# A change to a kernel

A Trainium2 kernel in raw Bass. Each change is traced through the code before it is run; then its result is given, and at the end why.

## The inputs

The reference program's inputs, by name, type and shape:

~~~text
x: float32 [4, 192, 128, 128]
L0_conv_temperature: float32 [4, 1, 1]
L0_conv_qkv_w: float32 [576, 192, 1, 1, 1]
L0_conv_qkv_dw_w: float32 [576, 1, 3, 3, 3]
L0_conv_proj_w: float32 [192, 192, 1, 1, 1]
L0_conv_fc_w: float32 [9, 12, 1, 1, 1]
L0_conv_fc_b: float32 [9]
L0_conv_dep_w: float32 [192, 9, 3, 3, 3]
L0_conv_dep_b: float32 [192]
L0_conv_gate_w1: float32 [96, 192, 1, 1]
L0_conv_gate_b1: float32 [96]
L0_conv_gate_w2: float32 [1, 96, 1, 1]
L0_conv_gate_b2: float32 [1]
L1_conv_Wk: float32 [192, 192]
L1_conv_Wv: float32 [192, 192]
L1_conv_Wr: float32 [192, 192]
L1_conv_Wo: float32 [192, 192]
L1_conv_ln_g: float32 [192]
L1_conv_ln_b: float32 [192]
L1_conv_w_decay: float32 [192]
L1_conv_u: float32 [192]
~~~

## The kernel

This version passes the check below. Parts that the changes do not touch are left out, as marked.

~~~python
import concourse.bass as bass
from concourse import mybir
from contextlib import ExitStack
F = mybir.dt.float32
ALU = mybir.AluOpType
ACT = mybir.ActivationFunctionType
AX = mybir.AxisListType
B, C, H, W = 4, 192, 128, 128
HW = H * W
HEADS, CPG = 4, 48
C3 = 3 * C
G3 = 3 * HEADS
GROUPS = 32
CG = C // GROUPS
HALF = C // 2
ROW = C3 * W
PAD_IMG = (H + 2) * ROW
GN_EPS = 1e-5
LN_EPS = 1e-5
def wait(engine, sem, value):
    if isinstance(value, int) and value <= 0:
        return
    engine.wait_ge(sem, value)
def own_wait(engine, passed):
    engine.sem_inc(passed, 1)
class Stage:
    def __init__(self, nc, name):
        self.nc, self.name, self.ctx, self.sems = nc, name, ExitStack(), []
    def __enter__(self):
        return self
    def __exit__(self, *e):
        self.ctx.close()
        self.nc.clear_and_free_semaphores(self.sems)
        self.nc.all_engine_barrier()
    def sb(self, name, shape):
        return self.ctx.enter_context(self.nc.sbuf_tensor(f"{self.name}_{name}", shape, F))
    def ps(self, name, shape):
        return self.ctx.enter_context(self.nc.psum_tensor(f"{self.name}_{name}", shape, F))
    def sem(self, name):
        self.sems.append(self.nc.alloc_semaphore(f"{self.name}_{name}"))
# ... lines 41 to 46 stand in the diff
    NL = PER // LOAD
    xg = x.rearrange("b (g c) h w -> (b g) (c h w)", g=GROUPS)
    with Stage(nc, "gs") as st:
        xt = st.sb("xt", [128, 2, LOAD])
# ... lines 51 to 56 stand in the diff
        @block.sync
        def _(sp):
            for n in range(2):
                sp.dma_start(xt[:, n, :], xg[:, n * LOAD:(n + 1) * LOAD]).then_inc(loaded[n], 16)
            with sp.Fori(1, NL // 2) as i:
# ... lines 62 to 69 stand in the diff
            with dve.Fori(0, NL // 2) as i:
                for h in range(2):
                    dve.wait_ge(loaded[h], 16 * i + 16)
                    for k in range(LOAD // BN):
                        last = nc.vector.bn_stats(bn[:, bass.ds((2 * i + h) * (LOAD // BN * 6) + 6 * k, 6)],
                                                  xt[:, h, k * BN:(k + 1) * BN])
                    last.then_inc(reduced, 1)
            dve.wait_ge(reduced, NL)
            nc.vector.bn_aggr(mv[:, :], bn[:, :]).then_inc(aggregated, 1)
            dve.wait_ge(aggregated, 1)
            nc.vector.tensor_scalar(out[:, 1:2], mv[:, 1:2], GN_EPS, None, ALU.add).then_inc(aggregated, 1)
            dve.wait_ge(rooted, 1)
# ... lines 82 to 87 stand in the diff
            nc.scalar.activation(mv[:, 1:2], out[:, 1:2], ACT.Sqrt).then_inc(rooted, 1)
def by_row(ap):
    return ap.rearrange("p (r w) -> p r w", w=W)
def pointwise(nc, x, stat0, w1t, gate_b1, w2t, gate_b2, u, gate_sums):
    M, NM = 112, 6
# ... lines 93 to 238 stand in the diff
    NG = CQK // GC
    BL = 256
    CP = CQK // 96
    VC = 64
    NV = C // VC
    VR = 16
    NR = H // 2 // VR
    S = NV * NR
    NZD = 2 * B
    assert B * S == NG and NR % 2 == 0
    uv = u.rearrange("c b (h w) -> h (c b) w", w=W)
    with Stage(nc, "dw") as st:
        wsm = st.sb("wsm", [96, CP, 9])
        wv = st.sb("wv", [128, NV, 9])
        band = st.sb("band", [96, CP, 3, BL])
        zero = st.sb("zero", [128, ROW // 128])
        it = st.sb("it", [128, 2, GC * B, W + 2])
        tt = st.sb("tt", [128, 2, GC * 3, H])
        ot = st.sb("ot", [128, 2, GC, B * W])
        vi = st.sb("vi", [128, 2, VR + 2, W + 2])
        vo = st.sb("vo", [128, 2, VR, W])
        po = [st.ps(f"p{c}", [128, B * W]) for c in range(GC)]
        wl, cleared, placed, bands_stored, zeros_stored, padded = map(
            st.sem, ("wl", "cleared", "placed", "bands_stored", "zeros_stored", "padded"))
        v_weights, passed = st.sem("v_weights"), st.sem("passed")
        loaded = [st.sem(f"loaded{h}") for h in range(2)]
        stored = [st.sem(f"stored{h}") for h in range(2)]
        v_loaded = [st.sem(f"v_loaded{h}") for h in range(2)]
        v_stored = [st.sem(f"v_stored{h}") for h in range(2)]
        product, by_act, tapped = map(st.sem, ("product", "by_act", "tapped"))
        block = st.block()
        def load(sp, n, h):
            for k in range(4):
                sp.dma_start(it[:, h, k * GC:(k + 1) * GC, 1:W + 1],
                             uv[:, bass.ds(n * (GC * B) + k * GC, GC), :]).then_inc(loaded[h], 16)
            rows = bands[bass.ds(n * (GC * 3), GC * 3), :]
            src = bass.AP(rows.tensor, rows.offset, [[1, H], [BL, GC * 3], [1, H]])
            sp.dma_start(tt[:, h, :, :], src).then_inc(loaded[h], 16)
        def store(sp, n, h):
            sp.wait_ge(by_act, GC * (n + 2))
            for b in range(B):
                img = d[b, ROW:ROW + C3 * HW].rearrange("(c h w) -> h c w", h=H, w=W)
                sp.dma_start(img[:, bass.ds(n * GC, GC), :], ot[:, h, :, b * W:(b + 1) * W]).then_inc(stored[h], 16)
        def v_loads(k):
            return sum(2 + (r % NR in (0, NR - 1)) for r in k)
        def load_v(sp, b, k):
            g, r = divmod(k, NR)
            c0 = CQK + VC * g
            for half in range(2):
                lo = H // 2 * half + VR * r - 1
                first, last = max(lo, 0), min(lo + VR + 2, H)
                part = slice(VC * half, VC * half + VC)
                src = u[c0:c0 + VC, b, first * W:last * W].rearrange("c (h w) -> c h w", w=W)
                sp.dma_start(vi[part, k % 2, first - lo:last - lo, 1:W + 1], src).then_inc(v_loaded[k % 2], 16)
                if last - first < VR + 2:
                    slot = 0 if lo < 0 else VR + 1
                    sp.dma_start(vi[part, k % 2, slot, 1:W + 1],
                                 d[0, 0:VC * W].rearrange("(p w) -> p w", w=W)).then_inc(v_loaded[k % 2], 16)
# ... lines 297 to 305 left out
        def _(sp):
# ... lines 307 to 320 left out
            for h in range(2):
                sp.sem_inc(stored[h], 1)
                sp.sem_inc(v_stored[h], 1)
                load_v(sp, 0, h)
                load(sp, h, h)
            def turns(b, last):
                for k in range(S):
                    n, h = S * b + k, k % 2
                    sp.wait_ge(product, GC * (n + 1))
# ... lines 330 to 332 left out
                    own_wait(sp, passed)
# ... lines 334 to 340 left out
            for h in range(2):
                sp.wait_ge(stored[h], 16 * B * (NG // 2) + 1)
# ... lines 343 to 350 left out
        def _(pe):
            with pe.Fori(0, NG // 2) as i:
                for h in range(2):
                    n = 2 * i + h
                    pe.wait_ge(loaded[h], 80 * i + 80)
                    for c in range(GC):
                        pe.wait_ge(by_act, GC * n + c + 1)
                        for dx in range(3):
                            mm = nc.tensor.matmul(po[c][:, :].rearrange("p (b w) -> p b w", b=B),
# ... lines 360 to 362 left out
                        mm.then_inc(product, 1)
        @block.scalar
        def _(act):
            act.sem_inc(by_act, GC)
            with act.Fori(0, NG // 2) as i:
                for h in range(2):
                    n = 2 * i + h
                    act.wait_ge(stored[h], 16 * B * i + 1)
                    for c in range(GC):
                        act.wait_ge(product, GC * n + c + 1)
                        nc.scalar.activation(ot[:, h, c, :], po[c][:, :], ACT.Copy).then_inc(by_act, 1)
        @block.vector
        def _(dve):
# ... lines 376 to 383 left out
            with dve.Fori(0, B) as b:
                for k in range(S):
# ... lines 386 to 388 left out
                    for tap in range(9):
                        dy, dx = divmod(tap, 3)
                        top = VR + 1 - dy
                        rows = slice(top, top - VR if top >= VR else None, -1)
                        src, w = vi[:, h, rows, dx:dx + W], wv[:, g, tap:tap + 1]
                        if tap == 0:
                            nc.vector.tensor_scalar(vo[:, h], src, w, None, ALU.mult).then_inc(tapped, 1)
                        else:
                            dve.wait_ge(tapped, 9 * n + tap)
                            nc.vector.scalar_tensor_tensor(vo[:, h], src, w, vo[:, h], ALU.mult, ALU.add).then_inc(tapped, 1)
def image(d, b):
    return d[b, ROW:ROW + C3 * HW].rearrange("(c t) -> c t", t=HW)
def gram_scores(nc, d, temperature, attn_d):
    QK, NI, E = 2 * CPG, B * HEADS, 24
    NE = QK // E
    with Stage(nc, "gr") as st:
# ... lines 405 to 418 left out
        loaded = [st.sem(f"loaded{h}") for h in range(2)]
        consts, vectors, product, normed, squared, reduced, copied, rooted, scored, small, stored = map(
# ... lines 421 to 448 left out
        def _(pe):
            pe.wait_ge(consts, 3)
            with pe.Fori(0, B) as b:
                for hd in range(HEADS):
# ... lines 453 to 456 left out
                    for w in range(W):
                        p = 64 * (w % 2)
                        mm = nc.tensor.matmul(pg[h][p:p + CPG, :], qk[:, h, 0:CPG, w], qk[:, h, CPG:QK, w],
# ... lines 460 to 517 left out
def branch_conv(nc, d, fcb, branch_w, branch_b, attn_d, rank_d, t):
    RIN, ROUT = 10, 8
    Q, S = 30, 32
    FLAG, TOP, LOW = Q, Q + 1, S + Q
    NB = H // ROUT
    JJ = C // CPG
    CQ = CPG // 4
    NBANK = 6
# ... lines 526 to 528 left out
    with Stage(nc, "bc") as st:
# ... lines 530 to 538 left out
        xt = st.sb("xt", [128, 2, CQ, 2 * W])
# ... lines 540 to 546 left out
        wl, consts, spread, rprod, rmade, flagged, tied, al, cmp, rank_stored = map(
            st.sem, ("wl", "consts", "spread", "rprod", "rmade", "flagged", "tied", "al", "cmp", "rank_stored"))
        p_loaded = [st.sem(f"p_loaded{h}") for h in range(2)]
        stored = [st.sem(f"stored{h}") for h in range(2)]
        product, added, turned, passed = map(st.sem, ("product", "added", "turned", "passed"))
        block = st.block()
        NL = 12
        def load(sp, i, b):
            for q in range(2):
                for part in range(3):
                    for quad in (q, q + 2):
                        lo = Q * quad
                        r = lo // G3 + part
                        first, last = max(lo, r * G3), min(lo + Q, (r + 1) * G3)
                        row = d[b, bass.ds((ROUT * i + r) * ROW, ROW)].rearrange("(k w n) -> w k n", k=NW, w=S)
                        c0 = (first - r * G3) * CPG
                        sp.dma_start(xp[S * quad:S * quad + S, b % 2, :, first - lo:last - lo, :].rearrange("p k s c -> p k (s c)"),
                                     row[:, :, c0:c0 + (last - first) * CPG]).then_inc(p_loaded[b % 2], 16)
# ... lines 565 to 637 left out
        def _(pe):
# ... lines 639 to 644 left out
            with pe.Fori(0, NB) as i:
                for h in range(2):
                    pe.wait_ge(turned, B * i + 2 * h + 2)
                    for q in range(CQ):
                        pe.wait_ge(added, 2 * CQ * i + CQ * h + q + 1)
                        for dx in range(3):
                            for c4 in range(4):
                                c = 4 * q + c4
                                mm = nc.tensor.matmul(po[q % NBANK][32 * c4:32 * c4 + 32, :, :],
                                                      wc[:, c, dx, :, :].rearrange("p j r -> p (j r)"),
                                                      z[:, h, c, :, dx:dx + W], start=dx == 0, stop=dx == 2,
                                                      skip_group_check=True)
                        mm.then_inc(product, 1)
        @block.vector
        def _(dve):
# ... lines 660 to 672 left out
            for n in range(9):
# ... lines 674 to 676 left out
                src = pr[n % 2][:, :].rearrange("p (c j a) -> p c j a", j=JJ, a=1).to_broadcast([128, CPG, JJ, ROUT])
# ... lines 678 to 732 left out
def attention_weights(nc, attn_d, rank_d, gate_sums, projt, pt_d):
    NI = B * HEADS
    NS = gate_sums.shape[1]
    with Stage(nc, "aw") as st:
# ... lines 737 to 749 left out
        loaded, step, kb, product, copied, expd, stored = map(
            st.sem, ("loaded", "step", "kb", "product", "copied", "expd", "stored"))
# ... lines 752 to 763 left out
        def _(dve):
# ... lines 765 to 783 left out
            nc.vector.tensor_tensor(e[:, :, :], e[:, :, :], sm[:, :].rearrange("p (n a) -> p n a", a=1).to_broadcast([CPG, NI, CPG]),
                                    ALU.mult).then_inc(step, 1)
            for n in range(NI):
                dve.wait_ge(product, n + 1)
# ... lines 788 to 794 left out
        def _(pe):
# ... lines 796 to 798 left out
            for n in range(NI):
                wait(pe, copied, n - 1)
                nc.tensor.matmul(po[n % 2][:, :], e[:, n, :], pj[:, n % HEADS, :], start=True, stop=True).then_inc(product, 1)
def apply_attention(nc, x, d, t, pt_d, x1, stat1):
    T, SUB = 1024, 512
    NJ = HW // T
    NS = HW // SUB
    NLT = C // 16
    with Stage(nc, "ap") as st:
# ... lines 808 to 810 left out
        xt = st.sb("xt", [HALF, 2, 2, T])
# ... lines 812 to 819 left out
        weights, passed = st.sem("weights"), st.sem("passed")
        loaded = [st.sem(f"loaded{h}") for h in range(2)]
        t_loaded = [st.sem(f"t_loaded{h}") for h in range(2)]
        stored = [st.sem(f"stored{h}") for h in range(2)]
        joined = st.sem("joined")
        product, added, consts, step, avg, rooted, s_stored, counted = map(
            st.sem, ("product", "added", "consts", "step", "avg", "rooted", "s_stored", "counted"))
        block = st.block()
        xv = x.rearrange("b (m p) h w -> b p m (h w)", m=2)
        tv = t.rearrange("j g (p r) (q b w) -> b (j g) q p r w", r=8, b=2, w=W)
        x1v = x1.rearrange("b (m p) t -> b p m t", m=2)
        def load(sp, j, b):
            v = image(d, b)[2 * C:3 * C, bass.ds(j * T, T)].rearrange("(k p) t -> p k t", k=2)
            sp.dma_start(vt[:, b % 2, :, :], v).then_inc(loaded[b % 2], 16)
            sp.dma_start(xt[:, b % 2, :, :], xv[b, :, :, bass.ds(j * T, T)]).then_inc(loaded[b % 2], 16)
        def load_t(act, j, b):
            for q in range(C // 16):
                m, p = divmod(16 * q, HALF)
                src = tv[b % 2, bass.ds(2 * j + b // 2, 1), q].rearrange("a p r w -> (a p) r w")
                act.dma_start(tt[p:p + 16, b % 2, m, :].rearrange("p (r w) -> p r w", w=W), src).then_inc(t_loaded[b % 2], 16)
        @block.sync
        def _(sp):
            for b in range(B):
                sp.dma_start(pw[:, b, :, :], pt_d[b].rearrange("(k p) o -> p k o", k=2)).then_inc(weights, 16)
            for h in range(2):
                sp.sem_inc(stored[h], 1)
            load(sp, 0, 0)
            load(sp, 0, 1)
            def turn(j, last):
                for b in range(B):
                    if not (last and b >= 2):
                        sp.wait_ge(added, 4 * (4 * j + b + 2))
                        own_wait(sp, passed)
                        load(sp, j if b < 2 else j + 1, (b + 2) % B)
                    sp.wait_ge(added, 4 * (4 * j + b + 2))
                    own_wait(sp, passed)
                    sp.dma_start(x1v[b, :, :, bass.ds(j * T, T)], xo[:, b % 2, :, :]).then_inc(stored[b % 2], 16)
# ... lines 857 to 863 left out
            for h in range(2):
                sp.wait_ge(stored[h], 16 * 2 * NJ + 1)
        @block.tensor
        def _(pe):
            pe.wait_ge(weights, 16 * B)
            with pe.Fori(0, NJ) as j:
                for b in range(B):
                    n = 4 * j + b
                    pe.wait_ge(loaded[b % 2], 32 * (2 * j + b // 2 + 1))
                    for q in range(2):
                        for m in range(2):
                            pe.wait_ge(joined, 4 * n + 2 * q + m + 1)
                            for k in range(2):
                                mm = nc.tensor.matmul(po[2 * q + m][:, :], pw[:, b, k, m * HALF:(m + 1) * HALF],
                                                      vt[:, b % 2, k, q * SUB:(q + 1) * SUB], start=k == 0, stop=k == 1)
                            mm.then_inc(product, 1)
# ... lines 880 to 884 left out
        def _(pool):
            nc.gpsimd.memset(grp[:, :, :], 1.0 / CG).then_inc(consts, 1)
            pool.wait_ge(consts, 1)
            nc.gpsimd.affine_select(out=grp[:, :, :], in_=grp[:, :, :], compare_op=ALU.is_ge, fill=0.0, base=0,
                                    pattern=[[-CG, HALF // CG], [0, CG]], channel_multiplier=1).then_inc(consts, 1)
            pool.wait_ge(consts, 2)
            nc.gpsimd.affine_select(out=grp[:, :, :], in_=grp[:, :, :], compare_op=ALU.is_ge, fill=0.0, base=CG - 1,
                                    pattern=[[CG, HALF // CG], [0, CG]], channel_multiplier=-1).then_inc(consts, 2)
        @block.vector
        def _(dve):
            dve.sem_inc(added, 4)
            dve.sem_inc(joined, 4)
            with dve.Fori(0, NJ) as j:
                for b in range(B):
                    n = 4 * j + b
                    dve.wait_ge(loaded[b % 2], 32 * (2 * j + b // 2 + 1))
                    dve.wait_ge(t_loaded[b % 2], 16 * NLT * (2 * j + b // 2 + 1))
                    dve.wait_ge(stored[b % 2], 16 * (2 * j + b // 2) + 1)
                    for q in range(2):
                        for m in range(2):
                            cols = slice(q * SUB, (q + 1) * SUB)
                            dve.wait_ge(product, 4 * n + 2 * q + m + 1)
                            nc.vector.tensor_tensor(xo[:, b % 2, m, cols], po[2 * q + m][:, :], tt[:, b % 2, m, cols],
                                                    ALU.add).then_inc(joined, 1)
                    for q in range(2):
                        for m in range(2):
                            cols = slice(q * SUB, (q + 1) * SUB)
                            dve.wait_ge(joined, 4 * n + 2 * q + m + 5)
                            nc.vector.tensor_tensor(xo[:, b % 2, m, cols], xo[:, b % 2, m, cols], xt[:, b % 2, m, cols],
                                                    ALU.add).then_inc(added, 1)
                    dve.wait_ge(added, 4 * (n + 2))
                    for q in range(2):
                        for m in range(2):
                            last = nc.vector.bn_stats(bn[:, 2 * b + m, bass.ds(12 * j + 6 * q, 6)],
                                                      xo[:, b % 2, m, q * SUB:(q + 1) * SUB])
                    last.then_inc(counted, 1)
            dve.wait_ge(counted, B * NJ)
# ... lines 922 to 925 left out
            nc.vector.tensor_tensor(sq[:, :, 1], mv[:, :, 0], mv[:, :, 0], ALU.mult)
            nc.vector.tensor_copy(sq[:, :, 0], mv[:, :, 0]).then_inc(step, 1)
            dve.wait_ge(step, 2)
            nc.vector.tensor_tensor(sq[:, :, 1], sq[:, :, 1], mv[:, :, 1], ALU.add).then_inc(step, 1)
# ... lines 930 to 932 left out
            dve.wait_ge(avg, 2)
            nc.vector.tensor_tensor(sq[:, :, 0], mv[:, :, 0], mv[:, :, 0], ALU.mult).then_inc(avg, 1)
            dve.wait_ge(avg, 3)
            nc.vector.scalar_tensor_tensor(sq[:, :, 1], mv[:, :, 1], GN_EPS, sq[:, :, 0], ALU.add, ALU.subtract).then_inc(avg, 1)
            dve.wait_ge(rooted, 1)
            nc.vector.reciprocal(ss[:, :, 0], sq[:, :, 0]).then_inc(step, 1)
            dve.wait_ge(step, 4)
            nc.vector.scalar_tensor_tensor(ss[:, :, 1], mv[:, :, 0], -1.0, ss[:, :, 0], ALU.mult, ALU.mult).then_inc(step, 1)
        @block.scalar
        def _(act):
            load_t(act, 0, 0)
            load_t(act, 0, 1)
            def turn(j, last):
                for b in range(B):
                    if not (last and b >= 2):
                        act.wait_ge(joined, 4 * (4 * j + b + 2))
                        own_wait(act, passed)
                        load_t(act, j if b < 2 else j + 1, (b + 2) % B)
            with act.Fori(0, NJ - 1) as j:
                turn(j, False)
            turn(NJ - 1, True)
            act.wait_ge(avg, 4)
# ... lines 955 to 979 stand in the diff
def load_weight(sp, w, wt, sem):
    for at in (WA, WB):
        sp.dma_start(w[:, at:at + LO], wt[0:LO, 0:LO]).then_inc(sem, 16)
    for p in (0, 64):
        sp.dma_start(w[p:p + 64, WX:WX + LO], wt[LO:C, 0:LO]).then_inc(sem, 16)
    for at in (WC, WE):
        sp.dma_start(w[:, at:at + 64], wt[0:LO, LO:C]).then_inc(sem, 16)
    for p in (0, 64):
        sp.dma_start(w[p:p + 64, WD + p:WD + p + 64], wt[LO:C, LO:C]).then_inc(sem, 16)
def project(nc, out, w, src, begin=True):
    mm = nc.tensor.matmul
    mm(out[:, 0, :], w[:, WA:WA + LO], src[:, 0, :], start=begin, stop=False, skip_group_check=True)
    mm(out[:, 2, :], w[:, WB:WB + LO], src[:, 2, :], start=begin, stop=False, skip_group_check=True)
    mm(out[:, 1, :], w[:, WD:WN], src[:, 1, :], start=begin, stop=False, skip_group_check=True)
    mm(out[:, 0, :], w[0:64, WX:WX + LO], src[0:64, 1, :], start=False, stop=True, skip_group_check=True)
    mm(out[:, 2, :], w[64:128, WX:WX + LO], src[64:128, 1, :], start=False, stop=True, skip_group_check=True)
    mm(out[0:64, 1, :], w[:, WC:WC + 64], src[:, 0, :], start=False, stop=True, skip_group_check=True)
    return mm(out[64:128, 1, :], w[:, WE:WE + 64], src[:, 2, :], start=False, stop=True, skip_group_check=True)
def scale_weight(nc, w, column, sem):
    for lo, hi, tile in W_PARTS:
        nc.vector.tensor_scalar(w[:, lo:hi], w[:, lo:hi], column[:, tile, 0:1], None, ALU.mult).then_inc(sem, 1)
def flat(ap):
    return ap.rearrange("p a t -> p (a t)")
def rows_of(ten, n):
    return ten[bass.ds(n, 1)].rearrange("a p t -> (a p) t")
# ... lines 1005 to 1014 left out
def wkv_backward(nc, pair, x1, stat1, wkt, wvt, decay, bonus, b_d, bv_d, y_d, mx_d):
    with Stage(nc, f"wb{pair}") as st:
        wk = st.sb("wk", [128, WN])
        wv = st.sb("wv", [128, WN])
        sc = st.sb("sc", [128, 3, 2])
# ... lines 1020 to 1024 left out
        xt = st.sb("xt", [128, 2, 3, CH])
# ... lines 1026 to 1042 left out
        pb = [st.ps(f"pb{k}", [1, 192]) for k in range(2)]
        cleared, vectors, weights, scaled, biased, consts, expd, passed = map(
            st.sem, ("cleared", "vectors", "weights", "scaled", "biased", "consts", "expd", "passed"))
        NV = 16 * 12
        loaded = [st.sem(f"loaded{h}") for h in range(2)]
# ... lines 1048 to 1059 left out
        def _(sp):
# ... lines 1061 to 1066 left out
            def step(n, h, t):
                if has(n):
                    wait(sp, v_done, n - 1)
                    own_wait(sp, passed)
                    tile_loads(sp, xt[:, h], x1, pair, bass.ds(chunk(n) * CH, CH), loaded[h])
                if has(n, 2):
                    c = chunk(n - 2)
                    sp.wait_ge(b_done, n - 1)
                    own_wait(sp, passed)
                    sp.dma_start(rows_of(b_d, c), flat(bl[:, h])).then_inc(b_stored[h], 16)
                    sp.wait_ge(bv_done, n - 1)
                    own_wait(sp, passed)
                    sp.dma_start(rows_of(bv_d, c), flat(bvl[:, h])).then_inc(bv_stored[h], 16)
                if has(n, 4):
                    sp.wait_ge(y_done, n - 3)
                    own_wait(sp, passed)
# ... lines 1083 to 1092 left out
        def _(pe):
            mm = nc.tensor.matmul
            pe.wait_ge(vectors, NV)
            pe.wait_ge(weights, 16 * 2 * LOADS_W)
            rows = ((0, 0, WA, 128, 0, 0, 128), (0, 1, WX, 128, 0, 0, 64), (0, 0, WC, 64, 128, 0, 128), (0, 1, WD, 64, 128, 0, 64),
# ... lines 1098 to 1102 left out
            pe.wait_ge(scaled, 12)
            pe.wait_ge(biased, 2)
            def step(n, h, t):
                if not has(n):
                    return
                pe.wait_ge(loaded[h], 64 * (t + 1))
                wait(pe, b_done, n)
                project(nc, pk, wk, xt[:, h]).then_inc(k_done, 1)
# ... lines 1111 to 1113 left out
                project(nc, pv, wv, xt[:, h], begin=False).then_inc(v_done, 1)
# ... lines 1115 to 1157 left out
        def _(dve):
# ... lines 1159 to 1168 left out
            rows = vrow[:, :, :].rearrange("p a t -> p (a t)")
# ... lines 1170 to 1236 left out
def wkv_forward(nc, pair, x1, stat1, wrt, wot, decay, bonus, ln_g, ln_b, b_d, bv_d, y_d, mx_d, out):
    with Stage(nc, f"wf{pair}") as st:
# ... lines 1239 to 1243 left out
        sc = st.sb("sc", [128, 3, 2])
# ... lines 1245 to 1253 left out
        xt = st.sb("xt", [128, 2, 3, CH])
# ... lines 1255 to 1259 left out
        sg = st.sb("sg", [128, 2, 3, CH])
# ... lines 1261 to 1281 left out
        cleared, ones_made, vectors, weights, scaled, consts, expd, folded, means, passed = map(
            st.sem, ("cleared", "ones_made", "vectors", "weights", "scaled", "consts", "expd", "folded", "means", "passed"))
        x_loaded, b_loaded, bv_loaded, y_loaded, r_loaded, stored = (
# ... lines 1285 to 1332 left out
        def _(pe):
            mm = nc.tensor.matmul
# ... lines 1335 to 1343 left out
            mm(pq[:, LO:LO + 64], one[0:64, :], wo[0:64, WD:WD + 64], start=False, stop=True,
               skip_group_check=True).then_inc(means, 1)
# ... lines 1346 to 1373 left out
        def _(act):
# ... lines 1375 to 1383 left out
            def step(n, h, t):
# ... lines 1385 to 1412 left out
                if has(n, 1):
# ... lines 1414 to 1419 left out
                    nc.scalar.activation(flat(sg[:, g]), flat(sg[:, g]), ACT.Ln, bias=onev[:, 0:1]).then_inc(lsg_done, 1)
                    act.wait_ge(lsg_done, n)
                    nc.scalar.activation(flat(sg[:, g]), flat(sg[:, g]), ACT.Exp, scale=-1.0).then_inc(sg_done, 1)
                if has(n, 2):
                    act.wait_ge(var_done, n - 1)
                    nc.scalar.activation(lv[:, :], var[:, :], ACT.Ln, bias=eps[:, 0:1]).then_inc(lv_done, 1)
# ... lines 1426 to 1432 left out
                if has(n, 3):
                    act.wait_ge(o_done, n - 2)
                    wait(act, stored[g], 64 * (t + h - 2))
# ... lines 1436 to 1440 left out
        def _(pool):
# ... lines 1442 to 1449 left out
            for k in range(2):
                pool.wait_ge(ones_made, k + 2)
                nc.gpsimd.memset(oneb[64 * k:64 * k + 64, 64 * k:64 * k + 64], 1.0 / C).then_inc(ones_made, 1)
            def step(n, h, t):
                if has(n):
# ... lines 1455 to 1457 left out
                    own_wait(pool, passed)
# ... lines 1459 to 1463 left out
        def _(dve):
# ... lines 1465 to 1471 left out
            nc.vector.tensor_scalar(nrb[:, :], pr[:, :, 0], -1.0, None, ALU.mult).then_inc(folded, 1)
            scale_weight(nc, wr, sc, scaled)
            scale_weight(nc, wo, lg, scaled)
            dve.wait_ge(scaled, 12)
# ... lines 1476 to 1481 left out
            def step(n, h, t):
                g = 1 - h
                if has(n):
                    wait(dve, d_done, n)
                    own_wait(dve, passed)
# ... lines 1487 to 1492 left out
                if has(n, 1):
                    dve.wait_ge(er_done, n)
                    nc.vector.tensor_scalar(flat(sg[:, g]), flat(sg[:, g]), 2.0 ** 60, None, ALU.min).then_inc(cl_done, 1)
# ... lines 1496 to 1504 left out
                if has(n, 1):
# ... lines 1506 to 1509 left out
                    for tile in range(3):
                        last = nc.vector.scalar_tensor_tensor(num[:, tile, :], bvf[:, g, tile, :], eu[:, tile, :],
                                                              pp[:, g, tile, 0:CH], ALU.mult, ALU.add)
# ... lines 1513 to 1518 left out
                if has(n, 1):
                    dve.wait_ge(rc_done, n)
                    dve.wait_ge(num_done, n)
                    nc.vector.tensor_tensor(flat(rc[:, :, :]), flat(num[:, :, :]), flat(rc[:, :, :]), ALU.mult).then_inc(yf_done, 1)
# ... lines 1523 to 1525 left out
                    nc.vector.tensor_tensor(flat(num[:, :, :]), flat(rc[:, :, :]), flat(yb[:, g]), ALU.add).then_inc(hs_done, 1)
                    dve.wait_ge(hs_done, n)
                    dve.wait_ge(sg_done, n)
                    wait(dve, o_done, n - 2)
                    nc.vector.tensor_tensor(flat(hh[:, g]), flat(num[:, :, :]), flat(sg[:, g]), ALU.mult).then_inc(h_done, 1)
                if has(n, 2):
                    dve.wait_ge(rs_done, n - 1)
                    nc.vector.tensor_tensor(flat(hh[:, h]), flat(hh[:, h]), flat(rs[:, :, :]), ALU.mult).then_inc(hn_done, 1)
            def carry(m, h):
                g = 1 - h
                dve.wait_ge(f_done, m + 1)
                if isinstance(m, int) and m == 0:
                    nc.vector.memset(qq[:, h, :, 0:1], 0.0)
                    nc.vector.memset(pp[:, h, :, 0:1], 0.0).then_inc(carried, 1)
                else:
                    dve.wait_ge(num_done, m)
                    nc.vector.tensor_tensor(qq[:, h, :, 0], qq[:, g, :, CH], fac[:, h, 0, :], ALU.mult)
                    nc.vector.tensor_tensor(pp[:, h, :, 0], pp[:, g, :, CH], fac[:, h, 0, :], ALU.mult).then_inc(carried, 1)
                dve.wait_ge(carried, m + 1)
            def scans(h, sums, term):
                for tile in range(3):
                    last = nc.vector.tensor_tensor_scan(sums[:, h, tile, 1:CH + 1], ew[:, tile, :].to_broadcast([128, CH]),
                                                        term[:, h, tile, :], sums[:, h, tile, 0:1], ALU.mult, ALU.add)
                return last
            wkv_steps(dve, step)
# ... lines 1551 to 1557 stand in the diff
    d = scratch("d", (B, PAD_IMG))
    attn_d = scratch("attn_d", (B * HEADS * CPG, CPG))
    rank_d = scratch("rank_d", (B * HEADS * CPG, CPG))
    t = scratch("t", (H // 8, 2, 128, 2 * C * W // 16))
    pt_d = scratch("pt_d", (B, C, C))
    x1 = scratch("x1", (B, C, HW))
    stat1 = scratch("stat1", (B, C, 2))
    b_d = scratch("b_d", (NCH, 128, 3 * CH))
    bv_d = scratch("bv_d", (NCH, 128, 3 * CH))
    y_d = scratch("y_d", (NCH, 128, 3 * CH))
    mx_d = scratch("mx_d", (128, NCH, 3))
    x = io["x"]
    group_stats(nc, x, stat0)
    pointwise(nc, x, stat0, io["w1t"], io["gate_b1"], io["gate_w2t"], io["gate_b2"], u, gate_sums)
    depthwise(nc, u, io["qkv_dw_w"], bands, d)
    gram_scores(nc, d, io["temperature"], attn_d)
    branch_conv(nc, d, io["fcb"], io["branch_w"], io["branch_b"], attn_d, rank_d, t)
    attention_weights(nc, attn_d, rank_d, gate_sums, io["projt"], pt_d)
    apply_attention(nc, x, d, t, pt_d, x1, stat1)
    o = out.rearrange("b c h w -> b c (h w)")
    for pair in range(B // 2):
        wkv_backward(nc, pair, x1, stat1, io["wkt"], io["wvt"], io["w_decay"], io["u"], b_d, bv_d, y_d, mx_d)
        wkv_forward(nc, pair, x1, stat1, io["wrt"], io["wot"], io["w_decay"], io["u"], io["ln_g"], io["ln_b"],
                    b_d, bv_d, y_d, mx_d, o)
def kernel(**inputs):
# ... lines 1583 to 1587 left out
    qkv_w = f("L0_conv_qkv_w").reshape(C3, C)
    gate_w1 = f("L0_conv_gate_w1").reshape(HALF, C)
    fc_w = f("L0_conv_fc_w").reshape(9, G3)
    arrays = {
        "x": f("x"),
        "w1t": np.concatenate([gate_w1.T, qkv_w.T], axis=1),
        "gate_b1": f("L0_conv_gate_b1"),
        "gate_w2t": f("L0_conv_gate_w2").reshape(1, HALF).T,
        "gate_b2": f("L0_conv_gate_b2"),
# ... lines 1597 to 1620 left out
~~~

## The check

Each version is built for the chip and then run in the instruction-level simulator with its race detector on. The run must end, and the outputs must be finite and agree with the reference within bounds. A version can fail by a data race, a semaphore race, a deadlock, NaN or inf, wrong values, a read of memory that it has not written, or a refusal by the build. The simulator fills memory that was never written with NaN and refuses most reads of bytes that still belong to an earlier tile. The race detector takes semaphore waits and drains, with what follows from them, as order. Queue order serves between TensorE's matmuls and transposes, except in the row-tile case below; on another engine it does not order a compute instruction's write after an earlier compute instruction's read, whatever the distance. It also counts as data races, when nothing orders them, two engines on one PSUM bank and 32-partition quadrant, reads included; two matmuls from different row tiles of one tiling mode into one bank and quadrant; and two Pool instructions in which different Q7 cores both read or both write the same 16 partitions, the cores being counted from each operand's start partition. A wait on an engine's compute instruction covers its earlier compute instructions. Most reads of SBUF or PSUM bytes last written under another tensor's name are refused, padding included.

## Change 1, to the kernel above

~~~diff
--- before.py
+++ after.py
@@ -41,6 +41,19 @@
         return self.sems[-1]
     def block(self):
         return self.ctx.enter_context(self.nc.Block())
+LO = 128
+def tile_loads(sp, dst, x1, pair, tok, sem):
+    b0, b1 = 2 * pair, 2 * pair + 1
+    sp.dma_start(dst[:, 0, :], x1[b0, 0:LO, tok]).then_inc(sem, 16)
+    sp.dma_start(dst[:, 2, :], x1[b1, 0:LO, tok]).then_inc(sem, 16)
+    sp.dma_start(dst[0:64, 1, :], x1[b0, LO:C, tok]).then_inc(sem, 16)
+    sp.dma_start(dst[64:128, 1, :], x1[b1, LO:C, tok]).then_inc(sem, 16)
+def tile_column(sp, dst, src, sem, second=None):
+    second = src if second is None else second
+    sp.dma_start(dst[:, 0, :], src[0:LO]).then_inc(sem, 16)
+    sp.dma_start(dst[:, 2, :], second[0:LO]).then_inc(sem, 16)
+    sp.dma_start(dst[0:64, 1, :], src[LO:C]).then_inc(sem, 16)
+    sp.dma_start(dst[64:128, 1, :], second[LO:C]).then_inc(sem, 16)
 def group_stats(nc, x, stat0):
     LOAD, BN = 4096, 512
     PER = CG * HW
@@ -51,6 +64,7 @@
         bn = st.sb("bn", [128, PER // BN * 6])
         mv = st.sb("mv", [128, 2])
         out = st.sb("out", [128, 2])
+        wide = st.sb("wide", [128, CG, 2])
         loaded = [st.sem(f"loaded{h}") for h in range(2)]
         reduced, aggregated, rooted, scaled, stored = map(st.sem, ("reduced", "aggregated", "rooted", "scaled", "stored"))
         block = st.block()
@@ -62,8 +76,8 @@
                 for h in range(2):
                     sp.wait_ge(reduced, 2 * i + h - 1)
                     sp.dma_start(xt[:, h, :], xg[:, bass.ds((2 * i + h) * LOAD, LOAD)]).then_inc(loaded[h], 16)
-            sp.wait_ge(scaled, 2)
-            sp.dma_start(stat0, out[:, :]).then_inc(stored, 16)
+            sp.wait_ge(scaled, 3)
+            sp.dma_start(stat0.rearrange("b (g c) s -> (b g) (c s)", c=CG), wide[:, :, :].rearrange("p c s -> p (c s)")).then_inc(stored, 16)
             sp.wait_ge(stored, 16)
         @block.vector
         def _(dve):
@@ -82,6 +96,8 @@
             nc.vector.reciprocal(out[:, 0:1], mv[:, 1:2]).then_inc(scaled, 1)
             dve.wait_ge(scaled, 1)
             nc.vector.tensor_scalar(out[:, 1:2], mv[:, 0:1], out[:, 0:1], -1.0, ALU.mult, ALU.mult).then_inc(scaled, 1)
+            dve.wait_ge(scaled, 2)
+            nc.vector.tensor_copy(wide[:, :, :], out[:, :].rearrange("p (a s) -> p a s", a=1).to_broadcast([128, CG, 2])).then_inc(scaled, 1)
         @block.scalar
         def _(act):
             act.wait_ge(aggregated, 2)
@@ -93,146 +109,173 @@
     T, SUB = 1024, 512
     NJ = HW // T
     FIRST = M - HALF
-    xv = x.rearrange("b (k p) h w -> b p k (h w)", k=2)
+    NBANK = 3
+    xv = x.rearrange("b c h w -> b c (h w)")
     with Stage(nc, "pw") as st:
-        wt = st.sb("wt", [HALF, 2, NM * M])
+        wlo = st.sb("wlo", [LO, NM * M])
+        whi = st.sb("whi", [128, NM * M])
         w2 = st.sb("w2", [HALF, 1])
+        w2r = st.sb("w2r", [HALF, 32])
         b1 = st.sb("b1", [HALF, 1])
-        b2 = st.sb("b2", [1, 1])
-        sc = st.sb("sc", [HALF, 2, B, 2])
-        xt = st.sb("xt", [HALF, 2, 2, T])
-        xh = st.sb("xh", [HALF, 2, 2, T])
-        ut = st.sb("ut", [M, 2, NM, T])
-        gh = st.sb("gh", [HALF, 2, SUB])
-        sg = st.sb("sg", [1, 2, SUB])
-        g0 = st.sb("g0", [1, 2, SUB])
-        gs = st.sb("gs", [1, 2 * B * NJ])
-        pt = [st.ps(f"p{m}", [M, SUB]) for m in range(NM)]
-        pz = st.ps("pz", [1, SUB])
-        weights, gsum_stored, passed = st.sem("weights"), st.sem("gsum_stored"), st.sem("passed")
+        b2 = st.sb("b2", [128, 1])
+        sc = st.sb("sc", [128, 2, 3, 2])
+        xt = st.sb("xt", [128, 2, 3, T])
+        xh = st.sb("xh", [128, 2, 3, T])
+        ut = st.sb("ut", [M, 2, 2, NM, T])
+        gh = st.sb("gh", [HALF, 2, 2, SUB])
+        sg = st.sb("sg", [128, SUB])
+        g0 = st.sb("g0", [128, SUB])
+        gs = st.sb("gs", [128, 2 * NJ])
+        pt = [[st.ps(f"p{k}{e}", [M, SUB]) for e in range(2)] for k in range(NBANK)]
+        pz = st.ps("pz", [128, SUB])
+        weights, spread, gsum_stored, passed = map(st.sem, ("weights", "spread", "gsum_stored", "passed"))
         loaded = [st.sem(f"loaded{h}") for h in range(2)]
         stored = [st.sem(f"stored{h}") for h in range(2)]
         normed, product, by_act, by_dve = map(st.sem, ("normed", "product", "by_act", "by_dve"))
-        P, A, D = NM + 1, 4, 5
+        NWL = 16 * 14
+        P, A, D = 2 * NM + 1, 7, 9
         RT, RS = T // W, SUB // W
-        def rows_back(lo, h, m, q):
+        def products(n, q, m):
+            return P * (n + 1) + NM * q + m + 1
+        def act_done(n, q, k):
+            return A * (n + 1) + 3 * q + k + 1
+        def dve_done(n, q, k):
+            return D * (n + 1) + 4 * q + k + 1
+        def rows_back(lo, h, e, m, q):
             top = RT - 1 - q * RS
             stop = top - RS
             rows = slice(top, stop if stop >= 0 else None, -1)
-            return ut[lo:M, h, m, :].rearrange("p (r w) -> p r w", w=W)[:, rows, :]
+            return ut[lo:M, h, e, m, :].rearrange("p (r w) -> p r w", w=W)[:, rows, :]
         block = st.block()
-        def load(sp, j, b):
-            sp.dma_start(xt[:, b % 2, :, :], xv[b, :, :, bass.ds(j * T, T)]).then_inc(loaded[b % 2], 16)
-        def store(sp, j, b):
-            h, n = b % 2, 4 * j + b
-            sp.wait_ge(by_act, 2 * A * (n + 1) + A)
-            sp.wait_ge(by_dve, 2 * D * (n + 1) + 2 * D)
+        def load(sp, j, h):
+            tile_loads(sp, xt[:, h], xv, h, bass.ds(j * T, T), loaded[h])
+        def store(sp, j, h):
+            n = 2 * j + h
+            sp.wait_ge(by_act, act_done(n, 1, 2))
+            sp.wait_ge(by_dve, dve_done(n, 1, 3))
             own_wait(sp, passed)
             back = (NJ - 1 - j) * T
-            sp.dma_start(u[0:FIRST, b, bass.ds(back, T)], ut[HALF:M, h, 0, :]).then_inc(stored[h], 16)
-            sp.dma_start(u[FIRST:C3, b, bass.ds(back, T)].rearrange("(m p) t -> p m t", p=M),
-                         ut[:, h, 1:NM, :]).then_inc(stored[h], 16)
+            for e in range(2):
+                b = 2 * h + e
+                sp.dma_start(u[0:FIRST, b, bass.ds(back, T)], ut[HALF:M, h, e, 0, :]).then_inc(stored[h], 16)
+                sp.dma_start(u[FIRST:C3, b, bass.ds(back, T)].rearrange("(m p) t -> p m t", p=M),
+                             ut[:, h, e, 1:NM, :]).then_inc(stored[h], 16)
         @block.sync
         def _(sp):
-            sp.dma_start(wt[:, :, :], w1t.rearrange("(k p) m -> p k m", k=2)).then_inc(weights, 16)
+            for h in range(2):
+                load(sp, 0, h)
+                tile_column(sp, sc[:, h], stat0[2 * h], weights, stat0[2 * h + 1])
+            sp.dma_start(wlo[:, :], w1t[0:LO, :]).then_inc(weights, 16)
+            for p in (0, 64):
+                sp.dma_start(whi[p:p + 64, :], w1t[LO:C, :]).then_inc(weights, 16)
             sp.dma_start(w2[:, :], w2t).then_inc(weights, 16)
             sp.dma_start(b1[:, :], gate_b1.rearrange("(p a) -> p a", a=1)).then_inc(weights, 16)
-            sp.dma_start(b2[:, :], gate_b2.rearrange("(p a) -> p a", a=1)).then_inc(weights, 16)
-            for b in range(B):
-                for k in range(2):
-                    g = b * GROUPS + k * (HALF // CG)
-                    src = bass.AP(stat0.tensor, 2 * g, [[2, HALF // CG], [0, CG], [1, 2]])
-                    sp.dma_start(sc[:, k, b, :], src).then_inc(weights, 16)
+            sp.dma_start(b2[:, :], bass.AP(gate_b2.tensor, 0, [[0, 128], [1, 1]])).then_inc(weights, 16)
             for h in range(2):
                 sp.sem_inc(stored[h], 1)
-            load(sp, 0, 0)
-            load(sp, 0, 1)
             def turn(j, last):
-                for b in range(B):
-                    if not (last and b >= 2):
-                        sp.wait_ge(normed, 4 * j + b + 1)
-                        load(sp, j if b < 2 else j + 1, (b + 2) % B)
-                    store(sp, j, b)
+                for h in range(2):
+                    if not last:
+                        sp.wait_ge(normed, 2 * j + h + 1)
+                        own_wait(sp, passed)
+                        load(sp, j + 1, h)
+                    store(sp, j, h)
             with sp.Fori(0, NJ - 1) as j:
                 turn(j, False)
             turn(NJ - 1, True)
-            sp.dma_start(gate_sums, gs[:, :]).then_inc(gsum_stored, 16)
+            sp.wait_ge(by_dve, D * (2 * NJ + 1))
+            sp.dma_start(gate_sums.rearrange("a (q n) -> (a q) n", q=4), gs[0:128:32, :]).then_inc(gsum_stored, 16)
             sp.wait_ge(gsum_stored, 16)
             for h in range(2):
-                sp.wait_ge(stored[h], 32 * 2 * NJ + 1)
+                sp.wait_ge(stored[h], 64 * NJ + 1)
         @block.gpsimd
         def _(pool):
-            pool.wait_ge(weights, 16 * 12)
+            pool.wait_ge(weights, NWL)
             with pool.Fori(0, NJ) as j:
-                for b in range(B):
-                    n = 4 * j + b
-                    pool.wait_ge(loaded[b % 2], 16 * (2 * j + b // 2 + 1))
-                    pool.wait_ge(product, 2 * P * n + 1)
+                for h in range(2):
+                    pool.wait_ge(loaded[h], 64 * (j + 1))
+                    pool.wait_ge(product, products(2 * j + h - 2, 1, NM))
                     own_wait(pool, passed)
-                    for k in range(2):
-                        last = nc.gpsimd.tensor_scalar(xh[:, b % 2, k, :], xt[:, b % 2, k, :],
-                                                       sc[:, k, b, 0:1], sc[:, k, b, 1:2], ALU.mult, ALU.add)
+                    for tile in range(3):
+                        last = nc.gpsimd.tensor_scalar(xh[:, h, tile, :], xt[:, h, tile, :],
+                                                       sc[:, h, tile, 0:1], sc[:, h, tile, 1:2], ALU.mult, ALU.add)
                     last.then_inc(normed, 1)
         @block.tensor
         def _(pe):
-            pe.sem_inc(product, 2 * P + 1)
-            pe.wait_ge(weights, 16 * 12)
+            mm = nc.tensor.matmul
+            pe.sem_inc(product, P * 2)
+            pe.wait_ge(weights, NWL)
+            pe.wait_ge(spread, 1)
             with pe.Fori(0, NJ) as j:
-                for b in range(B):
+                for h in range(2):
+                    n = 2 * j + h
+                    pe.wait_ge(normed, n + 1)
                     for q in range(2):
-                        s = (4 * j + b) * 2 + q
-                        if q == 0:
-                            pe.wait_ge(normed, 4 * j + b + 1)
-                        evacuated = [(by_act, A * s + 1), (by_dve, D * s + D + 2), (by_act, A * s + 2),
-                                     (by_dve, D * s + D + 3), (by_act, A * s + 3), (by_dve, D * s + D + 4)]
+                        cols = slice(q * SUB, (q + 1) * SUB)
+                        n1, q1 = (n - 1, 1) if q == 0 else (n, 0)
+                        evacuated = [(by_dve, dve_done(n1, q1, 2)), (by_act, act_done(n1, q1, 2)), (by_dve, dve_done(n1, q1, 3)),
+                                     (by_act, act_done(n, q, 0)), (by_dve, dve_done(n, q, 1)), (by_act, act_done(n, q, 1))]
                         for m in range(NM):
+                            pa, pb = pt[m % NBANK]
+                            wm = slice(m * M, (m + 1) * M)
                             pe.wait_ge(*evacuated[m])
-                            if m == 0:
-                                pe.wait_ge(by_dve, D * s + D + 1)
-                            for k in range(2):
-                                mm = nc.tensor.matmul(pt[m][:, :], wt[:, k, m * M:(m + 1) * M],
-                                                      xh[:, b % 2, k, q * SUB:(q + 1) * SUB],
-                                                      start=k == 0, stop=k == 1)
-                            mm.then_inc(product, 1)
-                        pe.wait_ge(by_act, A * s + A + 1)
-                        nc.tensor.matmul(pz[:, :], w2[:, :], gh[:, q, :], start=True, stop=True).then_inc(product, 1)
+                            if m == 3:
+                                pe.wait_ge(by_dve, dve_done(n, q, 0))
+                            mm(pa[:, :], wlo[:, wm], xh[:, h, 0, cols], start=True, stop=False, skip_group_check=True)
+                            mm(pb[:, :], wlo[:, wm], xh[:, h, 2, cols], start=True, stop=False, skip_group_check=True)
+                            mm(pa[:, :], whi[0:64, wm], xh[0:64, h, 1, cols], start=False, stop=True, skip_group_check=True)
+                            mm(pb[:, :], whi[64:128, wm], xh[64:128, h, 1, cols], start=False, stop=True,
+                               skip_group_check=True).then_inc(product, 1)
+                    pe.wait_ge(by_act, act_done(n, 1, 0))
+                    for i in range(4):
+                        last = mm(pz[32 * i:32 * i + 32, :], w2r[:, :], gh[:, i // 2, i % 2, :], start=True, stop=True,
+                                  skip_group_check=True)
+                    last.then_inc(product, 1)
         @block.scalar
         def _(act):
             act.sem_inc(by_act, A)
-            act.wait_ge(weights, 16 * 12)
+            act.wait_ge(weights, NWL)
             with act.Fori(0, NJ) as j:
-                for b in range(B):
+                for h in range(2):
+                    n = 2 * j + h
                     for q in range(2):
-                        s = (4 * j + b) * 2 + q
-                        cols = slice(q * SUB, (q + 1) * SUB)
-                        act.wait_ge(product, 2 * P + P * s + 2)
-                        nc.scalar.activation(gh[:, q, :], pt[0][0:HALF, :], ACT.Relu, bias=b1[:, 0:1]).then_inc(by_act, 1)
+                        act.wait_ge(product, products(n, q, 0) + P)
+                        for e in range(2):
+                            last = nc.scalar.activation(gh[:, q, e, :], pt[0][e][0:HALF, :], ACT.Relu, bias=b1[:, 0:1])
+                        last.then_inc(by_act, 1)
                         if q == 0:
-                            act.wait_ge(stored[b % 2], 32 * (2 * j + b // 2) + 1)
+                            act.wait_ge(stored[h], 64 * j + 1)
                         for m in (2, 4):
-                            act.wait_ge(product, 2 * P + P * s + m + 2)
-                            nc.scalar.activation(rows_back(0, b % 2, m, q), by_row(pt[m][:, :]), ACT.Copy).then_inc(by_act, 1)
-                        act.wait_ge(product, 2 * P + P * s + P + 1)
-                        act.wait_ge(by_dve, D * s + D)
-                        nc.scalar.activation(sg[:, q, :], pz[:, :], ACT.Sigmoid, bias=b2[:, 0:1]).then_inc(by_act, 1)
+                            act.wait_ge(product, products(n, q, m) + P)
+                            for e in range(2):
+                                last = nc.scalar.activation(rows_back(0, h, e, m, q), by_row(pt[m % NBANK][e][:, :]), ACT.Copy)
+                            last.then_inc(by_act, 1)
+                    act.wait_ge(product, products(n, 1, NM) + P)
+                    act.wait_ge(by_dve, D * (n + 1))
+                    nc.scalar.activation(sg[:, :], pz[:, :], ACT.Sigmoid, bias=b2[:, 0:1]).then_inc(by_act, 1)
         @block.vector
         def _(dve):
-            dve.sem_inc(by_dve, 2 * D)
+            dve.sem_inc(by_dve, D)
+            dve.wait_ge(weights, NWL)
+            nc.vector.tensor_copy(w2r[:, :], w2[:, :].to_broadcast([HALF, 32])).then_inc(spread, 1)
             with dve.Fori(0, NJ) as j:
-                for b in range(B):
+                for h in range(2):
+                    n = 2 * j + h
+                    dve.wait_ge(stored[h], 64 * j + 1)
                     for q in range(2):
-                        s = (4 * j + b) * 2 + q
-                        cols = slice(q * SUB, (q + 1) * SUB)
-                        if q == 0:
-                            dve.wait_ge(stored[b % 2], 32 * (2 * j + b // 2) + 1)
-                        dve.wait_ge(product, 2 * P + P * s + 2)
-                        nc.vector.tensor_copy(rows_back(HALF, b % 2, 0, q), by_row(pt[0][HALF:M, :])).then_inc(by_dve, 1)
+                        dve.wait_ge(product, products(n, q, 0) + P)
+                        for e in range(2):
+                            last = nc.vector.tensor_copy(rows_back(HALF, h, e, 0, q), by_row(pt[0][e][HALF:M, :]))
+                        last.then_inc(by_dve, 1)
                         for m in (1, 3, 5):
-                            dve.wait_ge(product, 2 * P + P * s + m + 2)
-                            nc.vector.tensor_copy(rows_back(0, b % 2, m, q), by_row(pt[m][:, :])).then_inc(by_dve, 1)
-                        dve.wait_ge(by_act, A * s + 2 * A)
-                        nc.vector.tensor_scalar(g0[:, q, :], sg[:, q, :], 0.0, None, ALU.max, ALU.add,
-                                                accum_out=gs[:, bass.ds(s, 1)]).then_inc(by_dve, 1)
+                            dve.wait_ge(product, products(n, q, m) + P)
+                            for e in range(2):
+                                last = nc.vector.tensor_copy(rows_back(0, h, e, m, q), by_row(pt[m % NBANK][e][:, :]))
+                            last.then_inc(by_dve, 1)
+                    dve.wait_ge(by_act, A * (n + 2))
+                    own_wait(dve, passed)
+                    nc.vector.tensor_scalar(g0[:, :], sg[:, :], 0.0, None, ALU.max, ALU.add,
+                                            accum_out=gs[:, bass.ds(n, 1)]).then_inc(by_dve, 1)
 def depthwise(nc, u, dww, bands, d):
     GC = 8
     CQK = 2 * C
@@ -955,25 +998,12 @@
             nc.scalar.activation(sq[:, :, 0], sq[:, :, 1], ACT.Sqrt).then_inc(rooted, 1)
 CH = 512
 NCH = HW // CH
-LO = 128
-def tile_loads(sp, dst, x1, pair, tok, sem):
-    b0, b1 = 2 * pair, 2 * pair + 1
-    sp.dma_start(dst[:, 0, :], x1[b0, 0:LO, tok]).then_inc(sem, 16)
-    sp.dma_start(dst[:, 2, :], x1[b1, 0:LO, tok]).then_inc(sem, 16)
-    sp.dma_start(dst[0:64, 1, :], x1[b0, LO:C, tok]).then_inc(sem, 16)
-    sp.dma_start(dst[64:128, 1, :], x1[b1, LO:C, tok]).then_inc(sem, 16)
 def tile_stores(sp, out, src, pair, tok, sem):
     b0, b1 = 2 * pair, 2 * pair + 1
     sp.dma_start(out[b0, 0:LO, tok], src[:, 0, :]).then_inc(sem, 16)
     sp.dma_start(out[b1, 0:LO, tok], src[:, 2, :]).then_inc(sem, 16)
     sp.dma_start(out[b0, LO:C, tok], src[0:64, 1, :]).then_inc(sem, 16)
     sp.dma_start(out[b1, LO:C, tok], src[64:128, 1, :]).then_inc(sem, 16)
-def tile_column(sp, dst, src, sem, second=None):
-    second = src if second is None else second
-    sp.dma_start(dst[:, 0, :], src[0:LO]).then_inc(sem, 16)
-    sp.dma_start(dst[:, 2, :], second[0:LO]).then_inc(sem, 16)
-    sp.dma_start(dst[0:64, 1, :], src[LO:C]).then_inc(sem, 16)
-    sp.dma_start(dst[64:128, 1, :], second[LO:C]).then_inc(sem, 16)
 WA, WX, WB, WC, WE, WD, WN = 0, 128, 256, 384, 448, 512, 640
 W_PARTS = ((WA, WX, 0), (WX, WB, 1), (WB, WC, 2), (WC, WE, 0), (WE, WD, 2), (WD, WN, 1))
 LOADS_W = 8
@@ -1551,7 +1581,7 @@
 def build(nc, io, out):
     def scratch(name, shape):
         return nc.dram_tensor(name, shape, F).ap()
-    stat0 = scratch("stat0", (B * GROUPS, 2))
+    stat0 = scratch("stat0", (B, C, 2))
     u = scratch("u", (C3, B, HW))
     gate_sums = scratch("gate_sums", (1, B * HW // 512))
     bands = scratch("bands", (2 * C * 3, 256))
~~~

### Trace

1. Hunks in diff order.
   - `LO`, `tile_loads` and `tile_column` move above `group_stats`, with bodies unchanged.
   - `group_stats` gains `wide` [128,6,2], a third `scaled` increment, and a store into the reshaped `stat0`.
   - `pointwise` buffers: weights become `wlo` and `whi`; new `w2r`; `b2` has 128 partitions; `sc`, `xt`, `xh` hold three tiles for two images; `ut`, `gh` gain dimension e; `sg`, `g0`, `gs` have 128 partitions. PSUM is six `pt` banks plus `pz`.
   - Counting: P=13, A=7, D=9, with helpers `products`, `act_done`, `dve_done`.
   - SP, Pool, PE, ACT and DVE streams are rewritten around n = 2j+h.
   - The old definitions are deleted, and `stat0` becomes (B, C, 2).

2. `group_stats`. `tensor_copy(wide...)` reads `out` after `dve.wait_ge(scaled, 2)`, which covers both columns. SP waits `scaled` 3. The target `"b (g c) s -> (b g) (c s)"` has b stride 384 and g stride 12; 32·12 = 384, so it merges. Source and target are both [128,12].

3. Weights count. `tile_column` gives 4 DMAs for each of two h, 8 in all; then `wlo` 1, `whi` 2, `w2`, `b1`, `b2` 3. The total 14 matches `NWL = 16 * 14`. `w2r` is written by DVE after that wait, and PE waits `spread` 1.

4. Space. `ut` takes 98304 bytes, `xt` and `xh` 24576 each, `gh` 8192, `wlo` and `whi` 2688 each, and `sg`, `g0` 2048 each. That is about 165,000 bytes, far below 208 KiB. Seven PSUM banks of eight are used.

5. Do the matmuls of different row tiles meet in one bank? `pa` takes a K=128 matmul and then rows 0:64; `pb` takes K=128 and then rows 64:128. The two 64-row tiles go to separate banks. The four `pz` matmuls have K=96 and fall in separate quadrants 32·i, each with `start=True`. There is no clash.

6. Does PE reuse a bank before it is evacuated? DVE order per q is m=0,1,3,5 (k=0..3); ACT order is relu, m=2, m=4 (k=0..2).
   - m=0 needs the earlier m=3: `dve_done(n1,q1,2)`.
   - m=1 needs m=4: `act_done(n1,q1,2)`.
   - m=2 needs m=5: `dve_done(n1,q1,3)`.
   - m=3 needs both bank-0 readers: `act_done(n,q,0)` and the extra `dve_done(n,q,0)`.
   - m=4 waits `dve_done(n,q,1)`, and m=5 waits `act_done(n,q,1)`.
   
   With seeds A=7 and D=9, the first relu gives 8 = `act_done(0,0,0)` and the first DVE copy gives 10 = `dve_done(0,0,0)`. The banks are covered. ACT reads partitions 0:96 of bank 0 and DVE reads 96:112, which are different quadrants.

7. Are the `product` consumers consistent? PE seeds with `pe.sem_inc(product, P * 2)`, so the semaphore starts at 26. The first `m == 0` increment gives 27. ACT waits `products(0,0,0) + P` = 13+1+13 = 27. The DVE waits also carry `+ P`. After iteration n is complete, the value is 26 + 13(n+1).

8. Does Pool wait for the old `xh` reads? Its line is `pool.wait_ge(product, products(2 * j + h - 2, 1, NM))`, without `+ P`. With n = 2j+h this is 13(n-1)+6+6+1 = 13n.
   - n=0: 0.
   - n=1: 13.
   - n=2: 26, which the seed alone meets.
   
   The slot `xh[:, 0]` at n=2 was filled at n=0 and is read by the n=0 matmuls. The last of those, q=1 m=5, brings `product` to 26+12 = 38. A wait for 26 does not cover it. In the middle, n=10 waits for 130, which is the value after n=7; the n=8 matmuls that read the same slot end at 26+13·8+12 = 142. The last, n=31, waits for 403, while the n=29 reads end at 415. The wait is one whole iteration short.

9. Is that gap closed by another wait? Pool at n=2 also waits `loaded[0]` ≥ 128, which needs load(1,0). SP issues that load after `sp.wait_ge(normed, 2 * j + h + 1)` = `normed` ≥ 1, which is Pool's own tile 0; it proves nothing about PE. `store(sp, 0, 0)`, whose waits would imply that the matmuls are done, comes after that load in SP's stream. `own_wait(pool, passed)` only increments `passed`. PE waits for `normed`, an edge in the opposite direction. For general n, the load is issued before the store of n-2, and the earlier store is that of n-3. No path runs from the n-2 matmuls to Pool's write of `xh[:, h]`. The old line `2 * P * n + 1` with seed 2P+1 and 2P per n did reach the end of n-2, so that protection is lost. Pool and PE are separate engines that only semaphores order, as the Trainium skill's architecture overview states. This is a write after read with nothing between.

10. The remaining places.
    - `xt` reload follows `normed`, so Pool's reads are finished.
    - `gh` rewritten at n follows `products(n,q,0)+P`, which implies that the `pz` matmuls of n-1 are done.
    - `pz` rewritten follows `act_done(n,1,0)`, after the sigmoid of n-1.
    - `sg` is rewritten after `by_dve` D(n+1), when the accumulate of n-1 is done; DVE reads it after A(n+2).
    - Stores add 64 per j per h, matching `64 * j + 1`, with 64·NJ+1 at the end.
    - `gate_sums` is 128 wide and is filled by 4 rows of 32 from `gs[0:128:32, :]`, whose 32 columns all get written.
    - The consumer of `gate_sums` order is in left-out lines.
    
    No wait here is unreachable, so the run does not stop.

11. Weighing. The `xh` overwrite is unordered for every n ≥ 2, beginning with n=2 against the n=0 matmuls, whatever the timing. The detector takes only semaphore order between Pool and PE, so it should report this first. Wrong values could follow if Pool really runs ahead, but they rank behind the race. The forecast is a data race on `xh` in `pointwise`.

Verdict before the run: it fails with a data race (chance of passing: 4 in 100).

### Result

The version failed with a data race.

~~~text
RaceCondition: Single-core race (core 0)
WRITE(pw_xh) without proper synchronization with prior op READ(pw_xh) which is PE instruction #9, but this WRITE is only synchronized with PE instructions through #0.
Prior Instruction I-499 :  PE Matmult wait:S[pw_by_dve]>=R[PE_tmp_496] out=[dt.float32@pw_p20_set:[[512, 112], [1, 512]]] in=[dt.float32@pw_xh_set:[[6144, 128], [1, 512]], dt.float32@pw_wlo_set+224:[[672, 128], [1, 112]]] start_tensor_calc=True stop_tensor_calc=False tile_size=(128, 128) tile_position=(0, 0) 
Current Instruction I-448 :  PL TensorScalarPtr out=[dt.float32@pw_xh_set:[[6144, 128], [1, 1024]]] in=[dt.float32@pw_xt_set:[[6144, 128], [1, 1024]], dt.float32@pw_sc_set:[[12, 128], [1, 1]], dt.float32@pw_sc_set+1:[[12, 128], [1, 1]]] op0=AluOpType.mult reverse0=False op1=AluOpType.add reverse1=False apply_transpose=False is_tensor_scalar_addr=False is_scalar_tensor_tensor=False is_tensor_tensor_scan=False negate_second_output=False 
~~~

## Trying a fix

Steps 8 and 9 found it. The Pool write I-448 into `pw_xh` meets PE matmul I-499, whose bank `pw_p20` marks m=2; Pool is ordered only through PE #0. The `product` wait has to gain the `+ P` that its other consumers carry.

~~~diff
--- before.py
+++ after.py
@@ -195,5 +195,5 @@
                 for h in range(2):
                     pool.wait_ge(loaded[h], 64 * (j + 1))
-                    pool.wait_ge(product, products(2 * j + h - 2, 1, NM))
+                    pool.wait_ge(product, products(2 * j + h - 2, 1, NM) + P)
                     own_wait(pool, passed)
                     for tile in range(3):
~~~

The wait becomes 13(n+1), exactly the value after PE finishes n-2, so `xh[:, h]` is overwritten only after its matmuls. For n=0 and n=1 it asks 13 and 26, both met by the seed, so no deadlock arises. The other printed counts agree. What remains is a second fault that the race hid, such as the order of `gate_sums` that left-out lines read; it seems unlikely. Chance of passing: 88 in 100.

The patched version passed the check.

The pass confirms that `+ P` cures the fault; the patched version was not run on a chip. The bank alone did not mark m=2, because `pt[m % NBANK]` gives `pw_p20` to m=5 as well; the message's offset 224 = 2·112 into `pw_wlo` and its wait on `pw_by_dve` do. The target counts the `pz` products of n-2 too, which do not read `xh`, so it is one count above the last `xh` read; the line before the change did the same. Nothing of the change is given up. The `gate_sums` worry rested on left-out lines; the run showed no fault there.

## Why change 1 failed

The deciding rule is in the Trainium skill's architecture overview: engines run in parallel, are ordered only by semaphores, and unsynced access to the same memory is a real hazard. Before the change the target `2 * P * n + 1` included the seed, so each reuse of an `xh` slot waited for the matmuls that read it. A chip could compute from overwritten `xh`; not run.

The trace in hindsight. The forecast was right. Step 8 decided it by evaluating the wait with the seed at the first reuse, the middle and the end; recounted, its figures hold. Step 9 holds too: it closed the indirect routes, since the reload follows only `normed` and precedes the store that would have implied the reads. Step 10 left the consumer of `gate_sums` to left-out lines. The pass of the patched version, in which only Pool's wait differs, settles for the simulator the bank, row-tile and `sg` questions of steps 5, 6 and 10.

To carry over. When a semaphore is seeded and a helper computes its targets, evaluate every caller with the seed included. A wait that the seed alone meets on the first reuse of a slot orders nothing at that reuse; unless another chain of waits or drains orders it, a reuse that overwrites what another compute engine reads races.
